# Expert FFN reworked from 64-row single-expert blocks to 128-row expert pairs, with new overflow indexing, a software-pipelined pair loop and deeper weight prefetch

A Trainium2 kernel in Tile, reviewed for correctness before it was run.

## The reference

~~~python
import numpy as np
import jax
import jax.numpy as jnp
def _softmax(x, axis=-1):
    return jax.nn.softmax(x, axis=axis)
def _gelu(x):
    return jax.nn.gelu(x, approximate=True)
def _silu(x):
    return jax.nn.silu(x)
def _sigmoid(x):
    return jax.nn.sigmoid(x)
def _layernorm(x, axis=-1, eps=1e-05):
    m = jnp.mean(x, axis=axis, keepdims=True)
    v = jnp.var(x, axis=axis, keepdims=True)
    return (x - m) / jnp.sqrt(v + eps)
def _scatter_add(tgt, idx, src, axis=0):
    return tgt.at[idx].add(src)
def _segment_sum(src, seg, n):
    return jax.ops.segment_sum(src, seg, n)
kernel_name = 'mk_gnn_ffn_d1_gnn_r64_52285f'
def setup_inputs(seed: int=0):
    np.random.seed(seed)
    _w = jnp.asarray
    def _rec_inputs():
        import jax
        import jax.numpy as jnp
        _gk = jax.random.key(seed)
        x = -0.000125 + 0.9999 * jax.random.normal(jax.random.fold_in(_gk, 1), (1024, 512), jnp.float32)
        src = jax.random.randint(jax.random.fold_in(_gk, 2), (16384,), 0, 1024, jnp.int32)
        dst = jax.random.randint(jax.random.fold_in(_gk, 3), (16384,), 0, 1024, jnp.int32)
        _o = jnp.argsort(dst, stable=True)
        src = src[_o]
        dst = dst[_o]
        edge_weight = jax.random.uniform(jax.random.fold_in(_gk, 12), (16384,), jnp.float32, 0.0, 0.999998)
        return (x, src, dst, edge_weight)
    x, src, dst, edge_weight = _rec_inputs()
    def _L0_gnn_setup():
        import jax, jax.numpy as jnp
        import numpy as np
        N_NODES = 1024
        key = jax.random.key(seed)
        k1, k2, k3, k4, k5 = jax.random.split(key, 5)
        in_dim, out_dim, n_edges = (512, 512, 8192)
        H = jax.random.normal(k1, (N_NODES, in_dim), dtype=jnp.float32)
        stdv = 1.0 / np.sqrt(out_dim)
        W = jax.random.uniform(k2, (in_dim, out_dim), minval=-stdv, maxval=stdv, dtype=jnp.float32)
        bias = jnp.zeros((out_dim,), dtype=jnp.float32)
        edge_row = jax.random.randint(k3, (n_edges,), 0, N_NODES, dtype=jnp.int32)
        edge_col = jax.random.randint(k4, (n_edges,), 0, N_NODES, dtype=jnp.int32)
        edge_val = jax.random.uniform(k5, (n_edges,), dtype=jnp.float32)
        return {'H': H, 'W': W, 'bias': bias, 'edge_row': edge_row, 'edge_col': edge_col, 'edge_val': edge_val}
    _L0_gnn_all = _L0_gnn_setup()
    _L0_gnn_in = {k: v for k, v in _L0_gnn_all.items() if k in ('W', 'bias')}
    del _L0_gnn_all
    def _L0_ffn_setup():
        import jax, jax.numpy as jnp
        import numpy as np
        B, S, D = (1, 64, 512)
        E, K, H = (64, 2, 256)
        HS = 32
        EPS = 1e-05
        key = jax.random.key(seed)
        ks = jax.random.split(key, 16)
        n = lambda k, shp, s=0.02: jax.random.normal(k, shp, dtype=jnp.float32) * s
        return {'x': jax.random.normal(ks[0], (B, S, D), dtype=jnp.float32), 'Wg': n(ks[1], (E, D)), 'bg': n(ks[2], (E,)), 'gamma': 1.0 + n(ks[3], (E, D)), 'beta': n(ks[4], (E, D)), 'W1': n(ks[5], (E, D, H)), 'b1': n(ks[6], (E, H)), 'W3': n(ks[7], (E, D, H)), 'b3': n(ks[8], (E, H)), 'W2': n(ks[9], (E, H, D)), 'b2': n(ks[10], (E, D)), 'gs': 1.0 + n(ks[11], (D,)), 'bs': n(ks[11], (D,)), 'Ws1': n(ks[12], (D, HS)), 'bs1': n(ks[12], (HS,)), 'Ws3': n(ks[13], (D, HS)), 'bs3': n(ks[13], (HS,)), 'Ws2': n(ks[14], (HS, D)), 'bs2': n(ks[15], (D,))}
    _L0_ffn_all = _L0_ffn_setup()
    _L0_ffn_in = {k: v for k, v in _L0_ffn_all.items() if k in ('Wg', 'bg', 'gamma', 'beta', 'W1', 'b1', 'W3', 'b3', 'W2', 'b2', 'gs', 'bs', 'Ws1', 'bs1', 'Ws3', 'bs3', 'Ws2', 'bs2')}
    del _L0_ffn_all
    return {'x': x, 'src': src, 'dst': dst, 'edge_weight': edge_weight, 'L0_gnn_W': _L0_gnn_in['W'], 'L0_gnn_bias': _L0_gnn_in['bias'], 'L0_ffn_Wg': _L0_ffn_in['Wg'], 'L0_ffn_bg': _L0_ffn_in['bg'], 'L0_ffn_gamma': _L0_ffn_in['gamma'], 'L0_ffn_beta': _L0_ffn_in['beta'], 'L0_ffn_W1': _L0_ffn_in['W1'], 'L0_ffn_b1': _L0_ffn_in['b1'], 'L0_ffn_W3': _L0_ffn_in['W3'], 'L0_ffn_b3': _L0_ffn_in['b3'], 'L0_ffn_W2': _L0_ffn_in['W2'], 'L0_ffn_b2': _L0_ffn_in['b2'], 'L0_ffn_gs': _L0_ffn_in['gs'], 'L0_ffn_bs': _L0_ffn_in['bs'], 'L0_ffn_Ws1': _L0_ffn_in['Ws1'], 'L0_ffn_bs1': _L0_ffn_in['bs1'], 'L0_ffn_Ws3': _L0_ffn_in['Ws3'], 'L0_ffn_bs3': _L0_ffn_in['bs3'], 'L0_ffn_Ws2': _L0_ffn_in['Ws2'], 'L0_ffn_bs2': _L0_ffn_in['bs2']}
def reference(x, src, dst, edge_weight, L0_gnn_W, L0_gnn_bias, L0_ffn_Wg, L0_ffn_bg, L0_ffn_gamma, L0_ffn_beta, L0_ffn_W1, L0_ffn_b1, L0_ffn_W3, L0_ffn_b3, L0_ffn_W2, L0_ffn_b2, L0_ffn_gs, L0_ffn_bs, L0_ffn_Ws1, L0_ffn_bs1, L0_ffn_Ws3, L0_ffn_bs3, L0_ffn_Ws2, L0_ffn_bs2):
    import jax
    import jax.numpy as jnp
    def _L0_gnn_ref(H, W, bias, edge_row, edge_col, edge_val):
        import jax, jax.numpy as jnp
        import numpy as np
        N_NODES = 1024
        HW = H @ W
        msgs = edge_val[:, None] * HW[edge_col]
        out = jax.ops.segment_sum(msgs, edge_row, num_segments=N_NODES)
        out = out + bias
        return jax.nn.relu(out)
    def _L0_ffn_ref(x, Wg, bg, gamma, beta, W1, b1, W3, b3, W2, b2, gs, bs, Ws1, bs1, Ws3, bs3, Ws2, bs2):
        import jax, jax.numpy as jnp
        import numpy as np
        B, S, D = (1, 64, 512)
        E, K, H = (64, 2, 256)
        HS = 32
        EPS = 1e-05
        shape = x.shape
        xt = x.reshape(-1, D)
        T = xt.shape[0]
        scores = jax.nn.sigmoid(xt @ Wg.T + bg)
        w, idx = jax.lax.top_k(scores, K)
        w = w / w.sum(-1, keepdims=True)
        cw = jnp.zeros((T, E), xt.dtype).at[jnp.arange(T)[:, None], idx].add(w)
        mu = xt.mean(-1, keepdims=True)
        var = ((xt - mu) ** 2).mean(-1, keepdims=True)
        nx = (xt - mu) * jax.lax.rsqrt(var + EPS)
        W1p = gamma[:, :, None] * W1
        b1p = b1 + jnp.einsum('ed,edh->eh', beta, W1)
        W3p = gamma[:, :, None] * W3
        b3p = b3 + jnp.einsum('ed,edh->eh', beta, W3)
        h1 = jnp.einsum('td,edh->eth', nx, W1p) + b1p[:, None, :]
        h3 = jnp.einsum('td,edh->eth', nx, W3p) + b3p[:, None, :]
        h = jax.nn.silu(h1) * h3
        hw = h * cw.T[:, :, None]
        y = jnp.einsum('eth,ehd->td', hw, W2) + cw @ b2
        nxs = nx * gs + bs
        hs = jax.nn.silu(nxs @ Ws1 + bs1) * (nxs @ Ws3 + bs3)
        z = hs @ Ws2 + bs2
        return (y + z).reshape(shape)
    x = x + _L0_gnn_ref(_layernorm(x, axis=-1), L0_gnn_W, L0_gnn_bias, src, dst, edge_weight)
    x = x + _L0_ffn_ref(_layernorm(x, axis=-1)[None], L0_ffn_Wg, L0_ffn_bg, L0_ffn_gamma, L0_ffn_beta, L0_ffn_W1, L0_ffn_b1, L0_ffn_W3, L0_ffn_b3, L0_ffn_W2, L0_ffn_b2, L0_ffn_gs, L0_ffn_bs, L0_ffn_Ws1, L0_ffn_bs1, L0_ffn_Ws3, L0_ffn_bs3, L0_ffn_Ws2, L0_ffn_bs2)[0]
    return x
_drawn_inputs = setup_inputs
def setup_inputs(seed=0):
    import zlib
    import numpy as np
    out = dict(_drawn_inputs(seed))
    spreads = {'L0_gnn_bias': (0.0, 0.1)}
    factors = {'L0_ffn_Wg': 2.8,
     'L0_ffn_bg': 8.0,
     'L0_ffn_gamma': 8.0,
     'L0_ffn_beta': 8.0,
     'L0_ffn_W1': 3.243,
     'L0_ffn_b1': 8.0,
     'L0_ffn_W3': 3.181,
     'L0_ffn_b3': 8.0,
     'L0_ffn_W2': 3.184,
     'L0_ffn_b2': 5.57,
     'L0_ffn_gs': 8.0,
     'L0_ffn_bs': 8.0,
     'L0_ffn_Ws1': 6.345,
     'L0_ffn_bs1': 8.0,
     'L0_ffn_Ws3': 6.176,
     'L0_ffn_bs3': 8.0,
     'L0_ffn_Ws2': 6.207,
     'L0_ffn_bs2': 3.941}
    for name, (base, spread) in spreads.items():
        noise = np.random.default_rng([zlib.crc32(name.encode()), seed]).standard_normal(out[name].shape)
        drawn = base * np.exp(spread * noise) if base else spread * noise
        out[name] = jnp.asarray(drawn.astype(out[name].dtype))
    for name, factor in factors.items():
        out[name] = (out[name] * factor).astype(out[name].dtype)
    return out
~~~

## The kernel before

This version passed the check below.

~~~python
from contextlib import ExitStack
import concourse.bass as bass
import concourse.tile as tile
from concourse import mybir
from concourse.bass import ds
from concourse.masks import make_identity
from concourse._compat import with_exitstack
F32 = mybir.dt.float32
I32 = mybir.dt.int32
AF = mybir.ActivationFunctionType
ALU = mybir.AluOpType
AX = mybir.AxisListType
ENG = mybir.EngineType
P = 128
EPS = 1e-5
AHEAD = 6
@with_exitstack
def kernel_body(
    ctx: ExitStack,
    tc: tile.TileContext,
    x: bass.AP,
    src: bass.AP,
    dst: bass.AP,
    edge_weight: bass.AP,
    gnn_W: bass.AP,
    gnn_bias: bass.AP,
    Wg: bass.AP,
    bg: bass.AP,
    gamma: bass.AP,
    beta: bass.AP,
    W1: bass.AP,
    b1: bass.AP,
    W3: bass.AP,
    b3: bass.AP,
    W2: bass.AP,
    b2: bass.AP,
    gs: bass.AP,
    bs: bass.AP,
    Ws1: bass.AP,
    bs1: bass.AP,
    Ws3: bass.AP,
    bs3: bass.AP,
    Ws2: bass.AP,
    bs2: bass.AP,
    out: bass.AP,
):
    nc = tc.nc
    N, D = x.shape
    NE = src.shape[0]
    E, _, H = W1.shape
    HS = Ws1.shape[1]
    NT = N // P
    KC = D // P
    HC = H // P
    EJ = NE // P
    NCH = EJ + NT - 1
    NCP = NCH + NCH % 2
    BT = 64
    NOVF = (2 * N - 1) // BT
    NB = E + NOVF
    const = ctx.enter_context(tc.tile_pool(name="const", bufs=1))
    wpool = ctx.enter_context(tc.tile_pool(name="weights", bufs=AHEAD))
    dram = ctx.enter_context(tc.tile_pool(name="dram", bufs=1, space=bass.MemoryType.DRAM))
    hw_d = dram.tile([N, D], F32, name="hw_d")
    nx_d = dram.tile([N, D], F32, name="nx_d")
    y_d = dram.tile([NB * BT, D], F32, name="y_d")
    ident = const.tile([P, P], F32, name="ident")
    make_identity(nc, ident)
    iota = const.tile([P, NCP], F32, name="iota")
    nc.gpsimd.iota(iota, pattern=[[1, NCP]], base=0, channel_multiplier=0,
                   allow_small_or_imprecise_dtypes=True)
    diff = const.tile([P, P], F32, name="diff")
    nc.gpsimd.iota(diff, pattern=[[1, P]], base=0, channel_multiplier=-1,
                   allow_small_or_imprecise_dtypes=True)
    before = const.tile([P, P], F32, name="before")
    nc.vector.tensor_scalar(before, diff, 0.0, None, op0=ALU.is_gt)
    ones = const.tile([P, P], F32, name="ones")
    nc.vector.memset(ones, 1.0)
    tokid = const.tile([P, NT], F32, name="tokid")
    nc.gpsimd.iota(tokid, pattern=[[P, NT]], base=0, channel_multiplier=1,
                   allow_small_or_imprecise_dtypes=True)
    eps = const.tile([P, 1], F32, name="eps")
    nc.vector.memset(eps, EPS)
    res = const.tile([P, NT, D], F32, name="res")
    def norm_stats(pool, rows, name):
        mv = pool.tile([P, NT, nc.vector.BN_AGGR_DIM], F32, name=f"mv_{name}")
        for i in range(NT):
            st = pool.tile([P, nc.vector.BN_STATS_DIM], F32, name="bnst", bufs=4)
            nc.vector.bn_stats(st, rows[:, i, :])
            nc.vector.bn_aggr(mv[:, i, :], st)
        sd = pool.tile([P, NT], F32, name=f"sd_{name}")
        nc.scalar.activation(sd, mv[:, :, 1], AF.Sqrt, bias=eps)
        rs = pool.tile([P, NT], F32, name=f"rs_{name}")
        nc.vector.reciprocal(rs, sd)
        return mv, rs
    def normalize(to, of, mv, rs, i):
        nc.vector.tensor_scalar(to, of, mv[:, i, 0:1], rs[:, i:i + 1],
                                op0=ALU.subtract, op1=ALU.mult)
    def transpose_rows(ps, rows, n):
        v = rows.rearrange("t (p k) -> t k p", k=KC)
        for k in range(KC):
            nc.tensor.transpose(ps[:, k, :], v[:, k, :], ident[:n, :n])
    with tc.tile_pool(name="graph", bufs=1) as gp:
        src_i = gp.tile([P, EJ], I32, name="src_i")
        nc.sync.dma_start(src_i, src.rearrange("(p j) -> p j", p=P))
        dst_i = gp.tile([P, EJ], I32, name="dst_i")
        nc.sync.dma_start(dst_i, dst.rearrange("(p j) -> p j", p=P))
        ew = gp.tile([P, EJ], F32, name="ew")
        nc.sync.dma_start(ew, edge_weight.rearrange("(p j) -> p j", p=P))
        xr = x.rearrange("(i p) d -> p i d", p=P)
        for i in range(0, NT, 2):
            nc.sync.dma_start(res[:, i:i + 2, :], xr[:, i:i + 2, :])
        w_sb = gp.tile([P, KC, D], F32, name="w_sb")
        nc.scalar.dma_start(w_sb, gnn_W.rearrange("(p k) n -> p k n", k=KC))
        bias_sb = gp.tile([1, D], F32, name="bias_sb")
        nc.scalar.dma_start(bias_sb, gnn_bias[None, :])
        zero = gp.tile([BT, D], F32, name="zero")
        nc.vector.memset(zero, 0.0)
        nc.scalar.dma_start(y_d[E * BT:, :].rearrange("(p r) d -> p r d", p=BT),
                            zero[:, None, :].to_broadcast([BT, NOVF, D]))
        def load(name, shape, of):
            t = const.tile(shape, F32, name=name)
            nc.gpsimd.dma_start(t, of)
            return t
        wg_sb = load("wg_sb", [E, D], Wg)
        gamma_sb = load("gamma_sb", [E, D], gamma)
        beta_sb = load("beta_sb", [E, D], beta)
        b1_sb = load("b1_sb", [E, H], b1)
        b3_sb = load("b3_sb", [E, H], b3)
        b2_sb = load("b2_sb", [E, D], b2)
        bg_sb = load("bg_sb", [1, E], bg[None, :])
        gs_sb = load("gs_sb", [P, KC], gs.rearrange("(p k) -> p k", k=KC))
        bs_sb = load("bs_sb", [P, KC], bs.rearrange("(p k) -> p k", k=KC))
        ws1_sb = load("ws1_sb", [P, KC, HS], Ws1.rearrange("(p k) m -> p k m", k=KC))
        ws3_sb = load("ws3_sb", [P, KC, HS], Ws3.rearrange("(p k) m -> p k m", k=KC))
        bs1_sb = load("bs1_sb", [HS, 1], bs1[:, None])
        bs3_sb = load("bs3_sb", [HS, 1], bs3[:, None])
        ws2_sb = const.tile([HS + 1, D], F32, name="ws2_sb")
        nc.gpsimd.dma_start(ws2_sb[:HS, :], Ws2)
        nc.gpsimd.dma_start(ws2_sb[HS:HS + 1, :], bs2[None, :])
        pk_s = gp.tile([P, NCP], I32, name="pk_s")
        dst_s = gp.tile([P, NCP], I32, name="dst_s")
        loc_s = gp.tile([P, NCP], F32, name="loc_s")
        ew_s = gp.tile([P, NCP], F32, name="ew_s")
        bank = gp.tile([1, NCP], I32, name="bank")
        with tc.tile_pool(name="sort", bufs=1) as sp, \
                tc.tile_pool(name="sort2", bufs=2) as sp2, \
                tc.tile_pool(name="onehots", bufs=6) as op, \
                tc.tile_pool(name="ps_a", bufs=2, space=bass.MemoryType.PSUM) as psa, \
                tc.tile_pool(name="ps_b", bufs=1, space=bass.MemoryType.PSUM) as psb:
            tmp_i = sp.tile([P, EJ], I32, name="tmp_i")
            nc.vector.tensor_scalar(tmp_i, src_i, 7, None, op0=ALU.logical_shift_right)
            blk = sp.tile([P, EJ], F32, name="blk")
            nc.vector.tensor_copy(blk, tmp_i)
            loc_i = sp.tile([P, EJ], I32, name="loc_i")
            nc.vector.tensor_scalar(loc_i, src_i, P - 1, None, op0=ALU.bitwise_and)
            packed = sp.tile([P, EJ], F32, name="packed")
            nc.vector.scalar_tensor_tensor(packed, dst_i, float(P), loc_i, op0=ALU.mult, op1=ALU.add)
            oh = sp.tile([P, NT, EJ], F32, name="oh")
            for b in range(NT):
                nc.vector.tensor_scalar(oh[:, b, :], blk, float(b), None, op0=ALU.is_equal)
            cnt = sp.tile([P, NT], F32, name="cnt")
            nc.vector.tensor_reduce(cnt, oh, AX.X, ALU.add)
            pc = psb.tile([P, 2, NT], F32, name="pc")
            nc.tensor.matmul(pc[:, 0, :], before, cnt, start=True, stop=True)
            nc.tensor.matmul(pc[:, 1, :], ones, cnt, start=True, stop=True)
            full_i = sp.tile([P, NT], I32, name="full_i")
            nc.vector.tensor_scalar(full_i, pc[:, 1, :], float(P - 1), None, op0=ALU.add)
            nch_i = sp.tile([P, NT], I32, name="nch_i")
            nc.vector.tensor_scalar(nch_i, full_i, 7, None, op0=ALU.logical_shift_right)
            nch = sp.tile([P, NT], F32, name="nch")
            nc.vector.tensor_copy(nch, nch_i)
            cend = sp.tile([P, NT], F32, name="cend")
            nc.vector.tensor_tensor_scan(cend, ones[:, :NT], nch, 0.0, op0=ALU.mult, op1=ALU.add)
            first = sp.tile([P, NT], F32, name="first")
            nc.vector.tensor_sub(first, cend, nch)
            nc.vector.tensor_scalar(first, first, float(P), -1.0, op0=ALU.mult, op1=ALU.add)
            nc.vector.tensor_add(first, first, pc[:, 0, :])
            rank = sp.tile([P, NT, EJ], F32, name="rank")
            for b in range(NT):
                nc.vector.tensor_tensor_scan(rank[:, b, :], ones[:, :EJ], oh[:, b, :],
                                             first[:, b:b + 1], op0=ALU.mult, op1=ALU.add)
            nc.vector.tensor_mul(rank, rank, oh)
            place = sp.tile([P, EJ], F32, name="place")
            nc.vector.tensor_reduce(place, rank.rearrange("p b j -> p j b"), AX.X, ALU.add)
            place_i = sp.tile([P, EJ], I32, name="place_i")
            nc.vector.tensor_copy(place_i, place)
            chunk_i = sp.tile([P, EJ], I32, name="chunk_i")
            nc.vector.tensor_scalar(chunk_i, place_i, 7, None, op0=ALU.logical_shift_right)
            chunk = sp.tile([P, EJ], F32, name="chunk")
            nc.vector.tensor_copy(chunk, chunk_i)
            lane_i = sp.tile([P, EJ], I32, name="lane_i")
            nc.vector.tensor_scalar(lane_i, place_i, P - 1, None, op0=ALU.bitwise_and)
            lane = sp.tile([P, EJ], F32, name="lane")
            nc.vector.tensor_copy(lane, lane_i)
            bank_f = sp.tile([1, NCP], F32, name="bank_f")
            nc.vector.memset(bank_f, 0.0)
            for b in range(NT - 1):
                nc.vector.scalar_tensor_tensor(bank_f, iota[0:1, :NCP], cend[0:1, b:b + 1], bank_f,
                                               op0=ALU.is_ge, op1=ALU.add)
            nc.vector.tensor_scalar(bank, bank_f, float(D), None, op0=ALU.mult)
            mv, rs = norm_stats(sp, res, "x")
            for i in range(NT):
                h = sp2.tile([P, D], F32, name="h")
                normalize(h, res[:, i, :], mv, rs, i)
                pt = psa.tile([P, KC, P], F32, name="pt")
                transpose_rows(pt, h, P)
                hT = sp2.tile([P, KC, P], F32, name="hT")
                nc.scalar.copy(hT, pt)
                ph = psa.tile([P, D], F32, name="ph")
                for k in range(KC):
                    nc.tensor.matmul(ph, hT[:, k, :], w_sb[:, k, :], start=(k == 0), stop=(k == KC - 1))
                hw = sp2.tile([P, D], F32, name="hw")
                nc.scalar.copy(hw, ph)
                nc.scalar.dma_start(hw_d[i * P:(i + 1) * P, :], hw)
            gT = const.tile([P, KC, E], F32, name="gT")
            bT = const.tile([P, KC, E], F32, name="bT")
            b1T = const.tile([P, HC, E], F32, name="b1T")
            b3T = const.tile([P, HC, E], F32, name="b3T")
            wgT = const.tile([P, KC, E], F32, name="wgT")
            for of, to in ((wg_sb, wgT), (gamma_sb, gT), (beta_sb, bT)):
                pe = psa.tile([P, KC, P], F32, name="pt")
                transpose_rows(pe[:, :, :E], of, E)
                nc.scalar.copy(to, pe[:, :, :E])
            for of, to in ((b1_sb, b1T), (b3_sb, b3T)):
                pe = psa.tile([P, KC, P], F32, name="pt")
                for c in range(HC):
                    nc.tensor.transpose(pe[:, c, :E], of[:, c * P:(c + 1) * P], ident[:E, :E])
                nc.scalar.copy(to, pe[:, :HC, :E])
            ps = psb.tile([P, 2, NCP], F32, name="ps")
            for j in range(EJ):
                lo = op.tile([P, P], F32, name="lo")
                nc.vector.tensor_scalar(lo, iota[:, :P], lane[:, j:j + 1], None, op0=ALU.is_equal)
                co = op.tile([P, 2, NCP], F32, name="co")
                for n, v in enumerate((packed, ew)):
                    nc.vector.tensor_scalar(co[:, n, :], iota[:, :NCP], chunk[:, j:j + 1], v[:, j:j + 1],
                                            op0=ALU.is_equal, op1=ALU.mult)
                nc.tensor.matmul(ps, lo, co, start=(j == 0), stop=(j == EJ - 1))
            nc.vector.tensor_copy(pk_s, ps[:, 0, :])
            nc.vector.tensor_scalar(dst_s, pk_s, 7, None, op0=ALU.logical_shift_right)
            nc.vector.tensor_scalar(pk_s, pk_s, P - 1, None, op0=ALU.bitwise_and)
            nc.vector.tensor_copy(loc_s, pk_s)
            nc.vector.tensor_copy(ew_s, ps[:, 1, :])
        with tc.tile_pool(name="gather", bufs=8) as gat, \
                tc.tile_pool(name="ps_acc", bufs=1, space=bass.MemoryType.PSUM) as psc, \
                tc.manual_schedule(engines={ENG.PE}):
            acc = psc.tile([P, NT * D], F32, name="acc")
            for b in range(NT):
                nc.tensor.matmul(acc[:, b * D:(b + 1) * D], ones[0:1, :], bias_sb, start=True, stop=False,
                                 skip_group_check=True)
            G = 8
            for c in range(NCH):
                if c % G == 0:
                    n = min(G, NCH - c)
                    _, at = nc.values_load_multi_w_load_instructions(
                        bank[0:1, c:c + n], engines=[ENG.PE], min_val=0, max_val=(NT - 1) * D)
                rows = gat.tile([P, D], F32, name="rows")
                nc.gpsimd.indirect_dma_start(
                    out=rows, out_offset=None, in_=hw_d[:, :],
                    in_offset=bass.IndirectOffsetOnAxis(ap=dst_s[:, c:c + 1], axis=0))
                so = gat.tile([P, P], F32, name="so")
                nc.vector.tensor_scalar(so, iota[:, :P], loc_s[:, c:c + 1], ew_s[:, c:c + 1],
                                        op0=ALU.is_equal, op1=ALU.mult)
                nc.tensor.matmul(acc[:, ds(at[c % G], D)], so, rows, start=False, stop=False,
                                 skip_group_check=True)
            for b in range(NT):
                nc.vector.scalar_tensor_tensor(res[:, b, :], acc[:, b * D:(b + 1) * D], 0.0, res[:, b, :],
                                               op0=ALU.max, op1=ALU.add)
    lists = const.tile([BT, NB], I32, name="lists")
    place = const.tile([P, 2, NT], I32, name="tplace")
    wts = const.tile([P, 2, NT], F32, name="wts")
    cw = const.tile([P, NT, E], F32, name="cw")
    hsT = const.tile([HS + 1, N], F32, name="hsT")
    novf_i = const.tile([1, 1], I32, name="novf_i")
    oexp_i = const.tile([1, NOVF], I32, name="oexp_i")
    with tc.tile_pool(name="route", bufs=1) as rp, \
            tc.tile_pool(name="route2", bufs=2) as rp2, \
            tc.tile_pool(name="ps_r2", bufs=2, space=bass.MemoryType.PSUM) as psa, \
            tc.tile_pool(name="ps_r1", bufs=1, space=bass.MemoryType.PSUM) as psb:
        mv, rs = norm_stats(rp, res, "r")
        xt = rp.tile([P, NT, D], F32, name="xt")
        for i in range(NT):
            normalize(xt[:, i, :], res[:, i, :], mv, rs, i)
        mv2, rs2 = norm_stats(rp, xt, "t")
        pl = psb.tile([P, NT, E], F32, name="pl")
        nxsT = rp.tile([P, KC, N], F32, name="nxsT")
        for i in range(NT):
            nx = rp2.tile([P, D], F32, name="nx")
            normalize(nx, xt[:, i, :], mv2, rs2, i)
            nc.scalar.dma_start(nx_d[i * P:(i + 1) * P, :], nx)
            pt = psa.tile([P, KC, P], F32, name="pt")
            transpose_rows(pt, xt[:, i, :], P)
            xtT = rp2.tile([P, KC, P], F32, name="xtT")
            nc.scalar.copy(xtT, pt)
            for k in range(KC):
                nc.tensor.matmul(pl[:, i, :], xtT[:, k, :], wgT[:, k, :], start=(k == 0), stop=False)
            nc.tensor.matmul(pl[:, i, :], ones[0:1, :], bg_sb, start=False, stop=True)
            pn = psa.tile([P, KC, P], F32, name="pt")
            transpose_rows(pn, nx, P)
            for k in range(KC):
                nc.vector.tensor_scalar(nxsT[:, k, i * P:(i + 1) * P], pn[:, k, :], gs_sb[:, k:k + 1],
                                        bs_sb[:, k:k + 1], op0=ALU.mult, op1=ALU.add)
        nc.vector.memset(hsT[HS:HS + 1, :], 1.0)
        TW = 512
        for t in range(0, N, TW):
            p1 = psa.tile([P, KC, P], F32, name="pt")
            p3 = psa.tile([P, KC, P], F32, name="pt")
            for w, p in ((ws1_sb, p1), (ws3_sb, p3)):
                for k in range(KC):
                    nc.tensor.matmul(p[:HS].rearrange("p a b -> p (a b)"), w[:, k, :], nxsT[:, k, t:t + TW],
                                     start=(k == 0), stop=(k == KC - 1))
            a1 = rp2.tile([HS, TW], F32, name="a1")
            nc.scalar.activation(a1, p1[:HS].rearrange("p a b -> p (a b)"), AF.Silu, bias=bs1_sb)
            nc.vector.scalar_tensor_tensor(hsT[:HS, t:t + TW], p3[:HS].rearrange("p a b -> p (a b)"),
                                           bs3_sb, a1, op0=ALU.add, op1=ALU.mult)
        score = rp.tile([P, NT, E], F32, name="score")
        nc.scalar.activation(score, pl, AF.Sigmoid)
        rev = rp.tile([P, E], F32, name="rev")
        nc.vector.tensor_scalar(rev, iota[:, :E], -1.0, float(E), op0=ALU.mult, op1=ALU.add)
        rev_b = rev[:, None, :].to_broadcast([P, NT, E])
        best = rp.tile([P, 2, NT], F32, name="best")
        expert = rp.tile([P, 2, NT], F32, name="expert")
        oh = rp.tile([P, 2, NT, E], F32, name="eoh")
        tmp = rp.tile([P, NT, E], F32, name="etmp")
        for n in range(2):
            nc.vector.tensor_reduce(best[:, n, :], score, AX.X, ALU.max)
            nc.vector.tensor_tensor(tmp, score, best[:, n, :, None].to_broadcast([P, NT, E]), ALU.is_equal)
            nc.vector.tensor_mul(tmp, tmp, rev_b)
            nc.vector.tensor_reduce(expert[:, n, :], tmp, AX.X, ALU.max)
            nc.vector.tensor_tensor(oh[:, n], rev_b, expert[:, n, :, None].to_broadcast([P, NT, E]),
                                    ALU.is_equal)
            if n == 0:
                nc.vector.scalar_tensor_tensor(score, oh[:, n], -2.0, score, op0=ALU.mult, op1=ALU.add)
        nc.vector.tensor_scalar(expert, expert, -1.0, float(E), op0=ALU.mult, op1=ALU.add)
        wsum = rp.tile([P, NT], F32, name="wsum")
        nc.vector.tensor_add(wsum, best[:, 0, :], best[:, 1, :])
        nc.vector.reciprocal(wsum, wsum)
        nc.vector.tensor_mul(wts, best, wsum[:, None, :].to_broadcast([P, 2, NT]))
        chosen = rp.tile([P, NT, E], F32, name="chosen")
        nc.vector.tensor_add(chosen, oh[:, 0], oh[:, 1])
        earlier = rp.tile([P, NT + 1, E], F32, name="earlier")
        nc.vector.memset(earlier[:, 0, :], 0.0)
        for i in range(NT):
            nc.vector.tensor_add(earlier[:, i + 1, :], earlier[:, i, :], chosen[:, i, :])
        pr = psb.tile([P, NT, E], F32, name="pr")
        nc.tensor.matmul(pr, before, chosen, start=True, stop=False)
        nc.tensor.matmul(pr, ones, earlier[:, :NT, :], start=False, stop=True)
        pm = psb.tile([P, E], F32, name="pm")
        nc.tensor.matmul(pm, ones, earlier[:, NT, :], start=True, stop=True)
        more_i = rp.tile([P, E], I32, name="more_i")
        nc.vector.tensor_scalar(more_i, pm, float(BT - 1), None, op0=ALU.add)
        nc.vector.tensor_scalar(more_i, more_i, 6, None, op0=ALU.logical_shift_right)
        more = rp.tile([P, E], F32, name="more")
        nc.vector.tensor_scalar(more, more_i, 1.0, -1.0, op0=ALU.max, op1=ALU.add)
        mend = rp.tile([P, E], F32, name="mend")
        nc.vector.tensor_tensor_scan(mend, ones[:, :E], more, 0.0, op0=ALU.mult, op1=ALU.add)
        mfirst = rp.tile([P, E], F32, name="mfirst")
        nc.vector.tensor_sub(mfirst, mend, more)
        nc.vector.tensor_copy(novf_i, mend[0:1, E - 1:E])
        ocmp = rp.tile([1, NOVF, E], F32, name="ocmp")
        nc.vector.tensor_tensor(ocmp, mend[0:1, None, :].to_broadcast([1, NOVF, E]),
                                iota[0:1, :NOVF, None].to_broadcast([1, NOVF, E]), ALU.is_le)
        oexp = rp.tile([1, NOVF], F32, name="oexp")
        nc.vector.tensor_reduce(oexp, ocmp, AX.X, ALU.add)
        nc.vector.tensor_scalar(oexp_i, oexp, float(E - 1), None, op0=ALU.min)
        trank = rp.tile([P, 2, NT], F32, name="trank")
        tfirst = rp.tile([P, 2, NT], F32, name="tfirst")
        mfirst_b = mfirst[:, None, :].to_broadcast([P, NT, E])
        for n in range(2):
            nc.vector.tensor_mul(tmp, oh[:, n], pr)
            nc.vector.tensor_reduce(trank[:, n, :], tmp, AX.X, ALU.add)
            nc.vector.tensor_mul(tmp, oh[:, n], mfirst_b)
            nc.vector.tensor_reduce(tfirst[:, n, :], tmp, AX.X, ALU.add)
        trank_i = rp.tile([P, 2, NT], I32, name="trank_i")
        nc.vector.tensor_copy(trank_i, trank)
        nth_i = rp.tile([P, 2, NT], I32, name="nth_i")
        nc.vector.tensor_scalar(nth_i, trank_i, 6, None, op0=ALU.logical_shift_right)
        nth = rp.tile([P, 2, NT], F32, name="nth")
        nc.vector.tensor_copy(nth, nth_i)
        slot_i = rp.tile([P, 2, NT], I32, name="slot_i")
        nc.vector.tensor_scalar(slot_i, trank_i, BT - 1, None, op0=ALU.bitwise_and)
        slot = rp.tile([P, 2, NT], F32, name="slot")
        nc.vector.tensor_copy(slot, slot_i)
        tblk = rp.tile([P, 2, NT], F32, name="tblk")
        nc.vector.tensor_add(tblk, tfirst, nth)
        nc.vector.scalar_tensor_tensor(tblk, tblk, float(E - 1), expert, op0=ALU.add, op1=ALU.subtract)
        nc.vector.scalar_tensor_tensor(tblk, nth, 0.5, tblk, op0=ALU.is_gt, op1=ALU.mult)
        nc.vector.tensor_add(tblk, tblk, expert)
        nc.vector.scalar_tensor_tensor(place, tblk, float(BT), slot, op0=ALU.mult, op1=ALU.add)
        pli = psb.tile([BT, NB], F32, name="pli")
        for i in range(NT):
            for n in range(2):
                so = rp2.tile([P, BT], F32, name="tso")
                nc.vector.tensor_scalar(so, iota[:, :BT], slot[:, n, i:i + 1], None, op0=ALU.is_equal)
                bo = rp2.tile([P, NB], F32, name="tbo")
                nc.vector.tensor_scalar(bo, iota[:, :NB], tblk[:, n, i:i + 1], tokid[:, i:i + 1],
                                        op0=ALU.is_equal, op1=ALU.mult)
                nc.tensor.matmul(pli, so, bo, start=(i == 0 and n == 0), stop=(i == NT - 1 and n == 1))
        nc.vector.tensor_copy(lists, pli)
        nc.vector.tensor_mul(cw, oh[:, 0], wts[:, 0, :, None].to_broadcast([P, NT, E]))
        nc.vector.tensor_mul(tmp, oh[:, 1], wts[:, 1, :, None].to_broadcast([P, NT, E]))
        nc.vector.tensor_add(cw, cw, tmp)
    bp = ctx.enter_context(tc.tile_pool(name="block", bufs=3))
    gb = ctx.enter_context(tc.tile_pool(name="rows", bufs=4))
    psx = ctx.enter_context(tc.tile_pool(name="ps_x", bufs=2, space=bass.MemoryType.PSUM))
    def load_expert(w1_of, w3_of, w2_of):
        w1 = wpool.tile([P, KC, H], F32, name="w1")
        nc.sync.dma_start(w1, w1_of.rearrange("o (p k) h -> p (o k) h", k=KC))
        w3 = wpool.tile([P, KC, H], F32, name="w3")
        nc.sync.dma_start(w3, w3_of.rearrange("o (p k) h -> p (o k) h", k=KC))
        w2 = wpool.tile([P, HC, D], F32, name="w2")
        nc.sync.dma_start(w2, w2_of.rearrange("o (c p) d -> p (o c) d", p=P))
        return w1, w3, w2
    def expert_block(weights, tokens, g, b, c1, c3, y_to):
        w1, w3, w2 = weights
        rows = gb.tile([BT, D], F32, name="xrows")
        nc.gpsimd.indirect_dma_start(
            out=rows, out_offset=None, in_=nx_d[:, :],
            in_offset=bass.IndirectOffsetOnAxis(ap=tokens, axis=0))
        pt = psx.tile([P, KC, BT], F32, name="xpt")
        transpose_rows(pt, rows, BT)
        xT = bp.tile([P, KC, BT], F32, name="xT")
        for k in range(KC):
            nc.vector.tensor_scalar(xT[:, k, :], pt[:, k, :], g[:, k:k + 1], b[:, k:k + 1],
                                    op0=ALU.mult, op1=ALU.add)
        ph = psx.tile([P, 2, HC, BT], F32, name="xph")
        for n, w in enumerate((w1, w3)):
            for c in range(HC):
                for k in range(KC):
                    nc.tensor.matmul(ph[:, n, c, :], w[:, k, c * P:(c + 1) * P], xT[:, k, :],
                                     start=(k == 0), stop=(k == KC - 1))
        a1 = bp.tile([P, HC, BT], F32, name="xa1")
        hT = bp.tile([P, HC, BT], F32, name="xhT")
        for c in range(HC):
            nc.scalar.activation(a1[:, c, :], ph[:, 0, c, :], AF.Silu, bias=c1[:, c:c + 1])
            nc.vector.scalar_tensor_tensor(hT[:, c, :], ph[:, 1, c, :], c3[:, c:c + 1], a1[:, c, :],
                                           op0=ALU.add, op1=ALU.mult)
        py = psx.tile([P, D], F32, name="xpy")[:BT, :]
        for c in range(HC):
            nc.tensor.matmul(py, hT[:, c, :], w2[:, c, :], start=(c == 0), stop=(c == HC - 1))
        y = bp.tile([BT, D], F32, name="xy")
        nc.scalar.copy(y, py)
        nc.scalar.dma_start(y_to, y)
    def other_outputs(i):
        pt = psx.tile([P, KC * BT], F32, name="xpt")
        nc.tensor.transpose(pt[:E, :P], cw[:, i, :], ident)
        cwT = bp.tile([E, P], F32, name="cwT")
        nc.scalar.copy(cwT, pt[:E, :P])
        pz = psx.tile([P, D], F32, name="xpy")
        nc.tensor.matmul(pz, hsT[:, i * P:(i + 1) * P], ws2_sb, start=True, stop=False)
        nc.tensor.matmul(pz, cwT, b2_sb, start=False, stop=True)
        nc.vector.tensor_add(res[:, i, :], res[:, i, :], pz)
    for e in range(E):
        if e % (E // NT) == E // NT // 2:
            other_outputs(e // (E // NT))
        weights = load_expert(W1[e:e + 1], W3[e:e + 1], W2[e:e + 1])
        expert_block(weights, lists[:, e:e + 1], gT[:, :, e], bT[:, :, e], b1T[:, :, e], b3T[:, :, e],
                     y_d[e * BT:(e + 1) * BT, :])
    more = nc.values_load(novf_i[0:1, 0:1], min_val=0, max_val=NOVF)
    with tc.For_i(0, more, 1) as m:
        e = nc.values_load(oexp_i[0:1, ds(m, 1)], engines=[ENG.SP, ENG.DVE], min_val=0, max_val=E - 1)
        weights = load_expert(W1[ds(e, 1)], W3[ds(e, 1)], W2[ds(e, 1)])
        tokens = bp.tile([BT, 1], I32, name="otok")
        nc.vector.tensor_copy(tokens, lists[:, ds(m + E, 1)])
        g = bp.tile([P, 2, KC], F32, name="og")
        c = bp.tile([P, 2, HC], F32, name="oc")
        for n, (to, of) in enumerate(((g, gT), (g, bT), (c, b1T), (c, b3T))):
            nc.vector.tensor_copy(to[:, n % 2, :, None], of[:, :, ds(e, 1)])
        expert_block(weights, tokens, g[:, 0], g[:, 1], c[:, 0], c[:, 1], y_d[ds((m + E) * BT, BT), :])
    for i in range(NT):
        for n in range(2):
            yr = gb.tile([P, D], F32, name=f"yr{n}")
            nc.gpsimd.indirect_dma_start(
                out=yr, out_offset=None, in_=y_d[:, :],
                in_offset=bass.IndirectOffsetOnAxis(ap=place[:, n, i:i + 1], axis=0))
            nc.vector.scalar_tensor_tensor(res[:, i, :], yr, wts[:, n, i:i + 1], res[:, i, :],
                                           op0=ALU.mult, op1=ALU.add)
        nc.sync.dma_start(out[i * P:(i + 1) * P, :], res[:, i, :])
_INS = ['x', 'src', 'dst', 'edge_weight', 'L0_gnn_W', 'L0_gnn_bias', 'L0_ffn_Wg', 'L0_ffn_bg',
        'L0_ffn_gamma', 'L0_ffn_beta', 'L0_ffn_W1', 'L0_ffn_b1', 'L0_ffn_W3', 'L0_ffn_b3', 'L0_ffn_W2',
        'L0_ffn_b2', 'L0_ffn_gs', 'L0_ffn_bs', 'L0_ffn_Ws1', 'L0_ffn_bs1', 'L0_ffn_Ws3', 'L0_ffn_bs3',
        'L0_ffn_Ws2', 'L0_ffn_bs2']
_OUTS = [((1024, 512), 'float32')]
def kernel(**inputs):
    import numpy as _np
    import concourse.bacc as _bacc
    import concourse.tile as _tile
    from concourse import mybir as _mybir
    from concourse.bass_utils import run_bass_kernel_spmd as _run
    nc = _bacc.Bacc("TRN2", target_bir_lowering=False, num_devices=1)
    arrays, args = {}, []
    for name in _INS:
        a = _np.ascontiguousarray(inputs[name])
        arrays[f"in_{name}_dram"] = a
        args.append(nc.dram_tensor(f"in_{name}_dram", a.shape, _mybir.dt.from_np(a.dtype), kind="ExternalInput").ap())
    for i, (shape, dtype) in enumerate(_OUTS):
        dt = _mybir.dt.from_np(_np.dtype(dtype))
        args.append(nc.dram_tensor(f"out_{i}_dram", shape, dt, kind="ExternalOutput").ap())
    with _tile.TileContext(nc) as tc:
        kernel_body(tc, *args)
    r = _run(nc, [arrays], core_ids=[0])
    got = tuple(r.results[0][f"out_{i}_dram"] for i in range(len(_OUTS)))
    return got[0]
~~~

## The change

The change packs the first 64 tokens of two neighbouring experts into one 128-row block, so that gather, transpose and store run on all partitions. Each expert's matmuls write their own half of the PSUM partitions. Tokens past an expert's 64th go to 128-row overflow blocks handled by a dynamic loop. Biases enter through a one-hot matmul, the PE order is fixed by hand so that one pair's output matmuls follow the next pair's hidden matmuls, and ten weight buffers let loads run further ahead.

~~~diff
--- before.py
+++ after.py
@@ -12,9 +12,9 @@
 AX = mybir.AxisListType
 ENG = mybir.EngineType
 P = 128
 EPS = 1e-5
-AHEAD = 6
+AHEAD = 10
 @with_exitstack
 def kernel_body(
     ctx: ExitStack,
     tc: tile.TileContext,
@@ -55,16 +55,17 @@
     EJ = NE // P
     NCH = EJ + NT - 1
     NCP = NCH + NCH % 2
     BT = 64
-    NOVF = (2 * N - 1) // BT
-    NB = E + NOVF
+    NP = E // 2
+    NOVF = 2 * N // (BT + 1)
+    NB = NP + NOVF
     const = ctx.enter_context(tc.tile_pool(name="const", bufs=1))
     wpool = ctx.enter_context(tc.tile_pool(name="weights", bufs=AHEAD))
     dram = ctx.enter_context(tc.tile_pool(name="dram", bufs=1, space=bass.MemoryType.DRAM))
     hw_d = dram.tile([N, D], F32, name="hw_d")
     nx_d = dram.tile([N, D], F32, name="nx_d")
-    y_d = dram.tile([NB * BT, D], F32, name="y_d")
+    y_d = dram.tile([NB * P, D], F32, name="y_d")
     ident = const.tile([P, P], F32, name="ident")
     make_identity(nc, ident)
     iota = const.tile([P, NCP], F32, name="iota")
     nc.gpsimd.iota(iota, pattern=[[1, NCP]], base=0, channel_multiplier=0,
@@ -113,21 +114,19 @@
         w_sb = gp.tile([P, KC, D], F32, name="w_sb")
         nc.scalar.dma_start(w_sb, gnn_W.rearrange("(p k) n -> p k n", k=KC))
         bias_sb = gp.tile([1, D], F32, name="bias_sb")
         nc.scalar.dma_start(bias_sb, gnn_bias[None, :])
-        zero = gp.tile([BT, D], F32, name="zero")
-        nc.vector.memset(zero, 0.0)
-        nc.scalar.dma_start(y_d[E * BT:, :].rearrange("(p r) d -> p r d", p=BT),
-                            zero[:, None, :].to_broadcast([BT, NOVF, D]))
         def load(name, shape, of):
             t = const.tile(shape, F32, name=name)
             nc.gpsimd.dma_start(t, of)
             return t
         wg_sb = load("wg_sb", [E, D], Wg)
         gamma_sb = load("gamma_sb", [E, D], gamma)
         beta_sb = load("beta_sb", [E, D], beta)
-        b1_sb = load("b1_sb", [E, H], b1)
-        b3_sb = load("b3_sb", [E, H], b3)
+        b13_sb = const.tile([P, 2, H], F32, name="b13_sb")
+        nc.vector.memset(b13_sb[E:, :, :], 0.0)
+        nc.gpsimd.dma_start(b13_sb[:E, 0, :], b1)
+        nc.gpsimd.dma_start(b13_sb[:E, 1, :], b3)
         b2_sb = load("b2_sb", [E, D], b2)
         bg_sb = load("bg_sb", [1, E], bg[None, :])
         gs_sb = load("gs_sb", [P, KC], gs.rearrange("(p k) -> p k", k=KC))
         bs_sb = load("bs_sb", [P, KC], bs.rearrange("(p k) -> p k", k=KC))
@@ -214,20 +213,13 @@
                 nc.scalar.copy(hw, ph)
                 nc.scalar.dma_start(hw_d[i * P:(i + 1) * P, :], hw)
             gT = const.tile([P, KC, E], F32, name="gT")
             bT = const.tile([P, KC, E], F32, name="bT")
-            b1T = const.tile([P, HC, E], F32, name="b1T")
-            b3T = const.tile([P, HC, E], F32, name="b3T")
             wgT = const.tile([P, KC, E], F32, name="wgT")
             for of, to in ((wg_sb, wgT), (gamma_sb, gT), (beta_sb, bT)):
                 pe = psa.tile([P, KC, P], F32, name="pt")
                 transpose_rows(pe[:, :, :E], of, E)
                 nc.scalar.copy(to, pe[:, :, :E])
-            for of, to in ((b1_sb, b1T), (b3_sb, b3T)):
-                pe = psa.tile([P, KC, P], F32, name="pt")
-                for c in range(HC):
-                    nc.tensor.transpose(pe[:, c, :E], of[:, c * P:(c + 1) * P], ident[:E, :E])
-                nc.scalar.copy(to, pe[:, :HC, :E])
             ps = psb.tile([P, 2, NCP], F32, name="ps")
             for j in range(EJ):
                 lo = op.tile([P, P], F32, name="lo")
                 nc.vector.tensor_scalar(lo, iota[:, :P], lane[:, j:j + 1], None, op0=ALU.is_equal)
@@ -265,9 +257,9 @@
                                  skip_group_check=True)
             for b in range(NT):
                 nc.vector.scalar_tensor_tensor(res[:, b, :], acc[:, b * D:(b + 1) * D], 0.0, res[:, b, :],
                                                op0=ALU.max, op1=ALU.add)
-    lists = const.tile([BT, NB], I32, name="lists")
+    lists = const.tile([P, NB], I32, name="lists")
     place = const.tile([P, 2, NT], I32, name="tplace")
     wts = const.tile([P, 2, NT], F32, name="wts")
     cw = const.tile([P, NT, E], F32, name="cw")
     hsT = const.tile([HS + 1, N], F32, name="hsT")
@@ -347,12 +339,12 @@
         nc.tensor.matmul(pr, ones, earlier[:, :NT, :], start=False, stop=True)
         pm = psb.tile([P, E], F32, name="pm")
         nc.tensor.matmul(pm, ones, earlier[:, NT, :], start=True, stop=True)
         more_i = rp.tile([P, E], I32, name="more_i")
-        nc.vector.tensor_scalar(more_i, pm, float(BT - 1), None, op0=ALU.add)
-        nc.vector.tensor_scalar(more_i, more_i, 6, None, op0=ALU.logical_shift_right)
+        nc.vector.tensor_scalar(more_i, pm, float(BT), float(BT - 1), op0=ALU.max, op1=ALU.add)
+        nc.vector.tensor_scalar(more_i, more_i, 7, None, op0=ALU.logical_shift_right)
         more = rp.tile([P, E], F32, name="more")
-        nc.vector.tensor_scalar(more, more_i, 1.0, -1.0, op0=ALU.max, op1=ALU.add)
+        nc.vector.tensor_copy(more, more_i)
         mend = rp.tile([P, E], F32, name="mend")
         nc.vector.tensor_tensor_scan(mend, ones[:, :E], more, 0.0, op0=ALU.mult, op1=ALU.add)
         mfirst = rp.tile([P, E], F32, name="mfirst")
         nc.vector.tensor_sub(mfirst, mend, more)
@@ -371,28 +363,39 @@
             nc.vector.tensor_reduce(trank[:, n, :], tmp, AX.X, ALU.add)
             nc.vector.tensor_mul(tmp, oh[:, n], mfirst_b)
             nc.vector.tensor_reduce(tfirst[:, n, :], tmp, AX.X, ALU.add)
         trank_i = rp.tile([P, 2, NT], I32, name="trank_i")
-        nc.vector.tensor_copy(trank_i, trank)
+        nc.vector.tensor_scalar(trank_i, trank, float(BT), None, op0=ALU.add)
         nth_i = rp.tile([P, 2, NT], I32, name="nth_i")
-        nc.vector.tensor_scalar(nth_i, trank_i, 6, None, op0=ALU.logical_shift_right)
+        nc.vector.tensor_scalar(nth_i, trank_i, 7, None, op0=ALU.logical_shift_right)
         nth = rp.tile([P, 2, NT], F32, name="nth")
         nc.vector.tensor_copy(nth, nth_i)
         slot_i = rp.tile([P, 2, NT], I32, name="slot_i")
-        nc.vector.tensor_scalar(slot_i, trank_i, BT - 1, None, op0=ALU.bitwise_and)
+        nc.vector.tensor_scalar(slot_i, trank_i, P - 1, None, op0=ALU.bitwise_and)
         slot = rp.tile([P, 2, NT], F32, name="slot")
         nc.vector.tensor_copy(slot, slot_i)
+        expert_i = rp.tile([P, 2, NT], I32, name="expert_i")
+        nc.vector.tensor_copy(expert_i, expert)
+        pair_i = rp.tile([P, 2, NT], I32, name="pair_i")
+        nc.vector.tensor_scalar(pair_i, expert_i, 1, None, op0=ALU.logical_shift_right)
+        pair = rp.tile([P, 2, NT], F32, name="pair")
+        nc.vector.tensor_copy(pair, pair_i)
+        even = rp.tile([P, 2, NT], F32, name="even")
+        nc.vector.scalar_tensor_tensor(even, pair, -2.0, expert, op0=ALU.mult, op1=ALU.add)
+        nc.vector.tensor_scalar(even, even, float(BT), float(-BT), op0=ALU.mult, op1=ALU.add)
+        nc.vector.scalar_tensor_tensor(even, nth, 0.5, even, op0=ALU.is_lt, op1=ALU.mult)
+        nc.vector.tensor_add(slot, slot, even)
         tblk = rp.tile([P, 2, NT], F32, name="tblk")
         nc.vector.tensor_add(tblk, tfirst, nth)
-        nc.vector.scalar_tensor_tensor(tblk, tblk, float(E - 1), expert, op0=ALU.add, op1=ALU.subtract)
+        nc.vector.scalar_tensor_tensor(tblk, tblk, float(NP - 1), pair, op0=ALU.add, op1=ALU.subtract)
         nc.vector.scalar_tensor_tensor(tblk, nth, 0.5, tblk, op0=ALU.is_gt, op1=ALU.mult)
-        nc.vector.tensor_add(tblk, tblk, expert)
-        nc.vector.scalar_tensor_tensor(place, tblk, float(BT), slot, op0=ALU.mult, op1=ALU.add)
-        pli = psb.tile([BT, NB], F32, name="pli")
+        nc.vector.tensor_add(tblk, tblk, pair)
+        nc.vector.scalar_tensor_tensor(place, tblk, float(P), slot, op0=ALU.mult, op1=ALU.add)
+        pli = psb.tile([P, NB], F32, name="pli")
         for i in range(NT):
             for n in range(2):
-                so = rp2.tile([P, BT], F32, name="tso")
-                nc.vector.tensor_scalar(so, iota[:, :BT], slot[:, n, i:i + 1], None, op0=ALU.is_equal)
+                so = rp2.tile([P, P], F32, name="tso")
+                nc.vector.tensor_scalar(so, iota[:, :P], slot[:, n, i:i + 1], None, op0=ALU.is_equal)
                 bo = rp2.tile([P, NB], F32, name="tbo")
                 nc.vector.tensor_scalar(bo, iota[:, :NB], tblk[:, n, i:i + 1], tokid[:, i:i + 1],
                                         op0=ALU.is_equal, op1=ALU.mult)
                 nc.tensor.matmul(pli, so, bo, start=(i == 0 and n == 0), stop=(i == NT - 1 and n == 1))
@@ -402,72 +405,113 @@
         nc.vector.tensor_add(cw, cw, tmp)
     bp = ctx.enter_context(tc.tile_pool(name="block", bufs=3))
     gb = ctx.enter_context(tc.tile_pool(name="rows", bufs=4))
     psx = ctx.enter_context(tc.tile_pool(name="ps_x", bufs=2, space=bass.MemoryType.PSUM))
-    def load_expert(w1_of, w3_of, w2_of):
-        w1 = wpool.tile([P, KC, H], F32, name="w1")
-        nc.sync.dma_start(w1, w1_of.rearrange("o (p k) h -> p (o k) h", k=KC))
-        w3 = wpool.tile([P, KC, H], F32, name="w3")
-        nc.sync.dma_start(w3, w3_of.rearrange("o (p k) h -> p (o k) h", k=KC))
+    def load_expert(queue, w1_of, w3_of, w2_of):
+        w13 = wpool.tile([P, 2, KC, H], F32, name="w13")
+        queue.dma_start(w13[:, 0], w1_of.rearrange("o (p k) h -> p (o k) h", k=KC))
+        queue.dma_start(w13[:, 1], w3_of.rearrange("o (p k) h -> p (o k) h", k=KC))
         w2 = wpool.tile([P, HC, D], F32, name="w2")
-        nc.sync.dma_start(w2, w2_of.rearrange("o (c p) d -> p (o c) d", p=P))
-        return w1, w3, w2
-    def expert_block(weights, tokens, g, b, c1, c3, y_to):
-        w1, w3, w2 = weights
-        rows = gb.tile([BT, D], F32, name="xrows")
+        queue.dma_start(w2, w2_of.rearrange("o (p c) d -> p (o c) d", c=HC))
+        return w13, w2
+    def gather(tokens):
+        rows = gb.tile([P, D], F32, name="xrows")
         nc.gpsimd.indirect_dma_start(
             out=rows, out_offset=None, in_=nx_d[:, :],
             in_offset=bass.IndirectOffsetOnAxis(ap=tokens, axis=0))
-        pt = psx.tile([P, KC, BT], F32, name="xpt")
-        transpose_rows(pt, rows, BT)
-        xT = bp.tile([P, KC, BT], F32, name="xT")
+        return rows
+    def scaled(rows, g, b):
+        n = g.shape[2]
+        pt = psx.tile([P, KC, P], F32, name="xpt")
+        transpose_rows(pt, rows, P)
+        xT = bp.tile([P, KC, P], F32, name="xT")
+        view = "p k (n t) -> p k n t"
+        over = [P, KC, n, P // n]
+        nc.vector.tensor_tensor(xT.rearrange(view, n=n), pt.rearrange(view, n=n),
+                                g[:, :, :, None].to_broadcast(over), ALU.mult)
+        nc.vector.tensor_tensor(xT.rearrange(view, n=n), xT.rearrange(view, n=n),
+                                b[:, :, :, None].to_broadcast(over), ALU.add)
+        return xT
+    def hidden(xT, parts):
+        r = P // len(parts)
+        ph = psx.tile([P, 2, H], F32, name="xph")
+        for n, ((w13, _), pick) in enumerate(parts):
+            nc.tensor.matmul(ph[n * r:(n + 1) * r], pick.to_broadcast([P, r]), b13_sb, start=True, stop=False)
         for k in range(KC):
-            nc.vector.tensor_scalar(xT[:, k, :], pt[:, k, :], g[:, k:k + 1], b[:, k:k + 1],
-                                    op0=ALU.mult, op1=ALU.add)
-        ph = psx.tile([P, 2, HC, BT], F32, name="xph")
-        for n, w in enumerate((w1, w3)):
-            for c in range(HC):
-                for k in range(KC):
-                    nc.tensor.matmul(ph[:, n, c, :], w[:, k, c * P:(c + 1) * P], xT[:, k, :],
-                                     start=(k == 0), stop=(k == KC - 1))
-        a1 = bp.tile([P, HC, BT], F32, name="xa1")
-        hT = bp.tile([P, HC, BT], F32, name="xhT")
+            for n, ((w13, _), pick) in enumerate(parts):
+                nc.tensor.matmul(ph[n * r:(n + 1) * r], xT[:, k, n * r:(n + 1) * r], w13[:, :, k, :],
+                                 start=False, stop=(k == KC - 1))
+        a1 = bp.tile([P, H], F32, name="xa1")
+        nc.scalar.activation(a1, ph[:, 0, :], AF.Silu)
+        h = bp.tile([P, H], F32, name="xh")
+        nc.vector.tensor_mul(h, a1, ph[:, 1, :])
+        return h
+    def turned(h):
+        pt = psx.tile([P, HC, P], F32, name="xpht")
+        v = h.rearrange("t (p c) -> t c p", c=HC)
         for c in range(HC):
-            nc.scalar.activation(a1[:, c, :], ph[:, 0, c, :], AF.Silu, bias=c1[:, c:c + 1])
-            nc.vector.scalar_tensor_tensor(hT[:, c, :], ph[:, 1, c, :], c3[:, c:c + 1], a1[:, c, :],
-                                           op0=ALU.add, op1=ALU.mult)
-        py = psx.tile([P, D], F32, name="xpy")[:BT, :]
+            nc.tensor.transpose(pt[:, c, :], v[:, c, :], ident)
+        hT = bp.tile([P, HC, P], F32, name="xhT")
+        nc.scalar.copy(hT, pt)
+        return hT
+    def outputs(hT, parts, y_to):
+        r = P // len(parts)
+        py = psx.tile([P, D], F32, name="xpy")
         for c in range(HC):
-            nc.tensor.matmul(py, hT[:, c, :], w2[:, c, :], start=(c == 0), stop=(c == HC - 1))
-        y = bp.tile([BT, D], F32, name="xy")
+            for n, ((_, w2), _) in enumerate(parts):
+                nc.tensor.matmul(py[n * r:(n + 1) * r], hT[:, c, n * r:(n + 1) * r], w2[:, c, :],
+                                 start=(c == 0), stop=(c == HC - 1))
+        y = bp.tile([P, D], F32, name="xy")
         nc.scalar.copy(y, py)
         nc.scalar.dma_start(y_to, y)
     def other_outputs(i):
-        pt = psx.tile([P, KC * BT], F32, name="xpt")
+        pt = psx.tile([P, KC * P], F32, name="xpt")
         nc.tensor.transpose(pt[:E, :P], cw[:, i, :], ident)
         cwT = bp.tile([E, P], F32, name="cwT")
         nc.scalar.copy(cwT, pt[:E, :P])
         pz = psx.tile([P, D], F32, name="xpy")
         nc.tensor.matmul(pz, hsT[:, i * P:(i + 1) * P], ws2_sb, start=True, stop=False)
         nc.tensor.matmul(pz, cwT, b2_sb, start=False, stop=True)
         nc.vector.tensor_add(res[:, i, :], res[:, i, :], pz)
-    for e in range(E):
-        if e % (E // NT) == E // NT // 2:
-            other_outputs(e // (E // NT))
-        weights = load_expert(W1[e:e + 1], W3[e:e + 1], W2[e:e + 1])
-        expert_block(weights, lists[:, e:e + 1], gT[:, :, e], bT[:, :, e], b1T[:, :, e], b3T[:, :, e],
-                     y_d[e * BT:(e + 1) * BT, :])
+    def pairs(q0, q1, others):
+        xTs, hTs = {}, {}
+        def front(q):
+            if q < q1:
+                xTs[q] = scaled(gather(lists[:, q:q + 1]), gT[:, :, 2 * q:2 * q + 2], bT[:, :, 2 * q:2 * q + 2])
+        def back(q):
+            if q >= q0:
+                hT, parts = hTs.pop(q)
+                outputs(hT, parts, y_d[q * P:(q + 1) * P, :])
+        front(q0)
+        front(q0 + 1)
+        for q in range(q0, q1):
+            parts = [(load_expert(nc.sync, W1[e:e + 1], W3[e:e + 1], W2[e:e + 1]), ident[:, e:e + 1])
+                     for e in (2 * q, 2 * q + 1)]
+            h = hidden(xTs.pop(q), parts)
+            back(q - 1)
+            if q in others:
+                other_outputs(others[q])
+            hTs[q] = (turned(h), parts)
+            front(q + 2)
+        back(q1 - 1)
+    with tc.manual_schedule(engines={ENG.PE}):
+        pairs(0, NP // 2, {1 + i * NP // NT: i for i in range(NT // 2)})
     more = nc.values_load(novf_i[0:1, 0:1], min_val=0, max_val=NOVF)
     with tc.For_i(0, more, 1) as m:
-        e = nc.values_load(oexp_i[0:1, ds(m, 1)], engines=[ENG.SP, ENG.DVE], min_val=0, max_val=E - 1)
-        weights = load_expert(W1[ds(e, 1)], W3[ds(e, 1)], W2[ds(e, 1)])
-        tokens = bp.tile([BT, 1], I32, name="otok")
-        nc.vector.tensor_copy(tokens, lists[:, ds(m + E, 1)])
-        g = bp.tile([P, 2, KC], F32, name="og")
-        c = bp.tile([P, 2, HC], F32, name="oc")
-        for n, (to, of) in enumerate(((g, gT), (g, bT), (c, b1T), (c, b3T))):
-            nc.vector.tensor_copy(to[:, n % 2, :, None], of[:, :, ds(e, 1)])
-        expert_block(weights, tokens, g[:, 0], g[:, 1], c[:, 0], c[:, 1], y_d[ds((m + E) * BT, BT), :])
+        e = nc.values_load(oexp_i[0:1, ds(m, 1)], engines=[ENG.Activation, ENG.DVE], min_val=0, max_val=E - 1)
+        weights = load_expert(nc.scalar, W1[ds(e, 1)], W3[ds(e, 1)], W2[ds(e, 1)])
+        tokens = bp.tile([P, 1], I32, name="otok")
+        nc.vector.tensor_copy(tokens, lists[:, ds(m + NP, 1)])
+        g = bp.tile([P, KC, 1], F32, name="og")
+        b = bp.tile([P, KC, 1], F32, name="ob")
+        pick = bp.tile([P, 1], F32, name="opick")
+        nc.vector.tensor_copy(g, gT[:, :, ds(e, 1)])
+        nc.vector.tensor_copy(b, bT[:, :, ds(e, 1)])
+        nc.vector.tensor_copy(pick, ident[:, ds(e, 1)])
+        parts = [(weights, pick)]
+        outputs(turned(hidden(scaled(gather(tokens), g, b), parts)), parts, y_d[ds((m + NP) * P, P), :])
+    with tc.manual_schedule(engines={ENG.PE}):
+        pairs(NP // 2, NP, {1 + i * NP // NT: i for i in range(NT // 2, NT)})
     for i in range(NT):
         for n in range(2):
             yr = gb.tile([P, D], F32, name=f"yr{n}")
             nc.gpsimd.indirect_dma_start(
~~~

## The check

The check is the build for the chip, then a run in the instruction-level simulator with its race detector on. The run must end, and the outputs must be finite and agree with the reference within bounds. The ways it can end:

A. it passes
B. a data race: two accesses to the same memory (SBUF, PSUM or DRAM) that nothing orders, a PSUM bank conflict among them
C. a semaphore race: a wait that different increments can meet, or an increment or clear that is not ordered with a wait and can change what the wait sees
D. deadlock or hang: instructions wait on each other for ever, whether the build finds the cycle, the simulator stops, or the run times out
E. NaN or inf turns up in an output or on the way
F. wrong values: finite, but they differ from the reference by more than the check allows
G. a read of memory that was never written or still holds another tile's data, or an access out of bounds
H. the build refuses the kernel: no space, an operand or instruction that the hardware rules do not allow, or a check of the builder such as low-precision accumulation
I. the chip stops the program with an error

## The review, before the run

**Routing indices: safe.** With `NP`=32, `NOVF`=2048//65=31 and `NB`=63, overflow blocks per expert are `(max(c,64)+63)>>7`. That gives 0 at c=64, 1 at 65 and at 192, and 2 at 193. `trank+64` gives `nth`=0 for ranks 0..63 and slots 64..127. `even` subtracts 64 for even experts only while `nth<0.5`. Overflow ranks 64..191 map to slots 0..127 of block 32+`tfirst`. `place` stays below 63·128.

**Layouts: safe.** `w13` uses d=p·4+k, as do `transpose_rows` and `gT`. `w2` is now `(p c)`, and `turned` reads `"t (p c) -> t c p"`, so the two agree.

**Bias matmul: safe.** `pick` is a one-hot column broadcast to r columns. `b13_sb[E:]` is zeroed, so no NaN meets a zero weight.

**PSUM banks.** `ps_x` has the tags `xpt`, `xph`, `xpht` and `xpy` with two buffers each, which is exactly eight banks. The route phase uses six.

**Accumulation groups.** The groups in `ph[n*r:(n+1)*r]` and in `py` interleave within one bank, on partitions 0–63 and 64–127. The Trainium skill's PSUM page says a first-matmul clear covers only the quadrants written, so the sums stay independent. A bank-wide group check would object, but that is a small risk.

**Pipeline slots.** The PE order is hidden(q), output(q-1), turned(q), front(q+2). At most two `xT` are live before hidden(q) and two `xhT` around back, against three buffers. Two pairs of weights are live, four of ten slots. No cycle was found.

**Overlap of `other_outputs`.** The keys 1, 5, …, 29 cover all eight i exactly once.

**Unwritten rows of `y_d`.** The zero fill is gone, so blocks beyond `more` stay unwritten. `place` never names them. Only a check over the whole `y_d[:, :]` source would complain.

**SBUF space: least trusted.** `const` and `weights` open first and stay open to the end, so every later pool must fit beside them. Bytes per partition:

- `const`: `res` 16384, `hsT` 4096, eight 2048-byte tiles' worth for `wg_sb`, `gamma_sb`, `beta_sb`, `b13_sb`, `b2_sb`, `ws2_sb`, `cw` and the four 512-byte squares, 3072 for `gT`, `bT`, `wgT`, plus small tiles. The total is about 42.4 KB.
- `weights`: `w13` 2·4·256·4=8192 and `w2` 2·512·4=4096, so 12288 × `AHEAD`=10 gives 122880. It was 73728 with `AHEAD = 6`.
- `route`: `xt` 16384, `nxsT` 16384, `ocmp` 31·64·4=7936 (reserved on every partition although it has one row), `eoh` 4096, `earlier` 2304, `score`, `etmp` and `chosen` 2048 each, and about 2.7 KB of small tiles. The total is about 55.9 KB.
- `route2`, two buffers: `nx`, `xtT` and `a1` at 2048 each, `tso` 512, `tbo` 252. The total is about 13.8 KB.

The route phase therefore needs about 42.4+122.9+69.7=235.0 thousand bytes, or 229.5 KiB. The Trainium skill's SBUF page gives 224 KiB per partition on trn2, about 208 KiB after the descriptor scratch. The shortfall is about 21 KiB against usable space, and the sum even exceeds the physical size. Before the change the same sum was about 182 KiB, which fitted.

Two other phases are tight as well. The graph and sort phase adds about 50.7 KB, for about 211 KiB. The block phase (`block` about 23.3 KB, `rows` 24.6 KB) lands almost exactly on 208 KiB. Eight weight buffers would fit all three phases.

This could pass only if the allocator placed the `weights` slots over route memory. The pool is opened before the graph phase so that loads can run early, and nothing in the code closes or delays it.

Chances: A 0.15, B 0.02, C 0.01, D 0.04, E 0.02, F 0.03, G 0.04, H 0.68, I 0.01.

Forecast: H

## The result

The version was refused by the build.

~~~text
ValueError: Not enough space for pool "onehots" with 9.375 kb per partition, max_allocated=0 in MemoryType.SB. There was 6.21875 kb per partition left
  Pool allocated at kernel.py:147
  line 544, in kernel: kernel_body(tc, *args)
~~~

## The repair

A later version passed the same check. Against the failing version:

~~~diff
--- before.py
+++ after.py
@@ -13,7 +13,7 @@
 ENG = mybir.EngineType
 P = 128
 EPS = 1e-5
-AHEAD = 10
+AHEAD = 8
 @with_exitstack
 def kernel_body(
     ctx: ExitStack,
~~~

## Why

The build refuses the kernel because the SBUF pools that are open together need more bytes per partition than there are. The line that causes it is `AHEAD = 10`, used in `tc.tile_pool(name="weights", bufs=AHEAD)`. That pool and `const` enter the function's exit stack, so both stay open to the end and every later pool must fit beside them.

The message can be rebuilt from the shapes. Pool `onehots` has six buffers for each of two tags.

- `lo` is 128·4 = 512 bytes.
- `co` is 2·`NCP`·4 = 1088 bytes, with `NCP` = 136.
- 6·1600 = 9600 bytes, which is the 9.375 kb in the message.

The pools around it are counted below, with small tiles rounded up to 32 bytes and the usual small sizes assumed for the statistics tiles.

| Pool | Bytes per partition |
|---|---|
| `const` | 42496 |
| `weights`, 10·(8192+4096) | 122880 |
| `graph` | 14496 |
| `sort` | 14304 |
| `sort2` | 12288 |
| Sum | 206464 (201.6 KiB) |

Adding the reported 6.21875 kb gives 207.84 KiB, within 160 bytes of the 208 KiB that the review used as the limit. The count fits only if `const` includes tiles written further down, such as `hsT` and `cw`, so the builder appears to charge a pool its full size. `onehots` lacked 9.375 − 6.21875 = 3.15625 kb. In code order it is the first pool that does not fit.

It is not the only one. The same count for the later phases, not run, gives:

| Phase | `AHEAD` 10 | `AHEAD` 9 | `AHEAD` 8 |
|---|---|---|---|
| graph and sort | 211.0 KiB | 199.0 | 187.0 |
| `route` + `route2` (69792 bytes) | 229.7 | 217.7 | 205.7 |
| `block` + `rows` (48000 bytes) | 208.4 | 196.4 | 184.4 |

The repair is the single line `AHEAD = 8`. Each buffer is 12 KiB, so it returns 24 KiB for the whole kernel. One buffer fewer would have cleared the reported pool. By the table it would then have stopped at the route phase, so eight is the deepest setting that fits. The repair cures the fault: every phase fits, the data flow is unchanged, and only the loads' lead is shorter. The later version passed the whole check.

Nothing else in the change enlarges the phase that the build named, and the rest passed untouched with eight buffers. Merging `w1` and `w3` into `w13` keeps an expert's weights at 12288 bytes. `const` became slightly smaller (`b1T` and `b3T` are gone), and `graph` lost the 2048-byte `zero` tile. The version before, at `AHEAD = 6`, comes to about 166 KiB in the graph phase and 182 KiB in the route phase, so it had room.

The evidence does not settle where the remaining 160 bytes go, nor does any run show the builder's answer for nine buffers.

## On a chip

The limit is real: the Trainium skill's SBUF page gives 224 KiB per partition on trn2 and about 208 KiB after the descriptor scratch, and by count the route phase exceeds even the first figure. No program was built, so nothing could reach a chip.

## The review in hindsight

The review was right in both letter and cause. The deciding step was to add up the pools that are open together, starting from "`const` and `weights` open first and stay open to the end". It priced a weight buffer at 12288 bytes and multiplied by ten. Its eight-buffer remedy is the repair that passed.

One real flaw lies in the ordering. It put the route phase forward and called the graph and sort phase "tight as well", although its own figure of about 211 KiB was already above the 208 KiB it used as the limit. That phase comes first in the code, and its last SBUF pool, `onehots`, is the one the build named. Comparing each phase with the limit in code order would have pointed to that phase, and a running sum of its pools to `onehots`.

The block phase was likewise said to land "almost exactly on 208 KiB". The sum is 208.4 KiB, which is over. Neither point changed the forecast.

## What to carry to other kernels

When a change raises the buffer count of a pool that stays open for the whole kernel, multiply out its bytes per partition and add it to every later phase, not only to the phase that uses it. Compare each sum with the usable SBUF, about 208 KiB per partition on trn2. Choose the count from the largest phase: the pool named in the error is only the first that does not fit, and a fix sized to that pool alone can fail further down.
